# A change to a kernel

A Trainium2 kernel in raw Bass. Each change is traced through the code before it is run; then its result is given, and at the end why.

## The inputs

The reference program's inputs, by name, type and shape:

~~~text
L0_attn_x: float32 [4, 1024, 256]
L0_attn_W_qkv: float32 [768, 256]
L0_attn_W_out: float32 [256, 256]
L0_ffn_shared_w1: float32 [1024, 256]
L0_ffn_shared_b1: float32 [1024]
L0_ffn_shared_w2: float32 [256, 1024]
L0_ffn_shared_b2: float32 [256]
L0_ffn_router_w: float32 [8, 256]
L0_ffn_router_b: float32 [8]
L0_ffn_spec_w1: float32 [8, 1024, 256]
L0_ffn_spec_b1: float32 [8, 1024]
L0_ffn_spec_w2: float32 [8, 256, 1024]
L0_ffn_spec_b2: float32 [8, 256]
~~~

## The kernel

This version passes the check below. Parts that the changes do not touch are left out, as marked.

~~~python
from contextlib import ExitStack, contextmanager
import concourse.bass as bass
from concourse import mybir
F32 = mybir.dt.float32
I32 = mybir.dt.int32
HALF = mybir.dt.bfloat16
ALU = mybir.AluOpType
ACT = mybir.ActivationFunctionType
X = mybir.AxisListType.X
P = 128
B, T, D = 4, 1024, 256
N_TOK = B * T
HEADS, HD = 16, 16
BUCKET = 64
FF = 1024
EXPERTS = 8
TOP = 2
KC = D // P
FC = FF // P
TILES = N_TOK // P
BT = T // P
GH = P // HD
CW = P + GH
NW = CW + GH
TILE = 2 * P
SLOT_TILES = TOP * N_TOK // TILE + EXPERTS - 1
SLOTS = SLOT_TILES * TILE
SHARED = N_TOK // TILE
REGION = 13424
HEAD = 8
TAIL = HEAD + SLOT_TILES
N_FFN = SHARED + SLOT_TILES
EW = 2 * KC * FF
ALL_W = (EXPERTS + 1) * EW
W_CHUNKS = TILES
CHUNK = ALL_W // W_CHUNKS
NEG = -0.5
EPS = 1e-5
A_LAG = 5
GROUP = 4
GROUPS = TILES // GROUP
IN_YO = TILES - GROUP
OFFSET = 2
GUARD = 1e-6 * HD ** 0.5
C_ID = 0
C_MASK = C_ID + P
C_TRI = C_MASK + CW
C_ONE = C_TRI + P
C_REV = C_ONE + P
C_SEG = C_REV + EXPERTS
C_THR = C_SEG + EXPERTS * TILES
C_J = C_THR + TILES // 2
C_NEG = C_J + SLOT_TILES
C_RB = C_NEG + 1
C_N = C_RB + EXPERTS
def build(nc, xT_d, x_d, wqkv_d, wout_d, ffn_d, b1_d, b2_d, rw_d, const_d, out_d):
    with ExitStack() as ctx:
        def sb(name, shape, dt):
            return ctx.enter_context(nc.sbuf_tensor(name, shape, dt))
        def sem(name):
            return ctx.enter_context(nc.semaphore(name))
        def sems(name, n):
            return [sem(f"{name}{i}") for i in range(n)]
        res_d = nc.dram_tensor("residual_rows", (N_TOK, D), F32, kind="Internal").ap()
        tok_d = nc.dram_tensor("token_rows_split", (N_TOK, 2 * D), HALF, kind="Internal").ap()
        slot_d = nc.dram_tensor("slot_rows_split", (SLOTS, 2 * D), HALF, kind="Internal").ap()
        ytok_d = nc.dram_tensor("shared_out_rows", (N_TOK, D), F32, kind="Internal").ap()
        yslot_d = nc.dram_tensor("slot_out_rows", (SLOTS, D), F32, kind="Internal").ap()
        W = sb("weights", [P, 2 * ALL_W], HALF)
        const = sb("const", [P, C_N], F32)
        ident_h = sb("ident_h", [P, P], HALF)
        b1 = sb("b1", [P, (EXPERTS + 1) * FC], F32)
        b2s = sb("b2_shared", [P, D], F32)
        rw = sb("rw", [P, KC, EXPERTS], F32)
        zero = sb("zero", [P, SLOTS * 2 * D // (TILES * P)], HALF)
        logits = sb("logits", [P, TILES, EXPERTS], F32)
        gate = sb("gate", [P, TOP, TILES], F32)
# ... lines 78 to 83 left out
        mask = const[:, C_MASK:C_MASK + CW]
        region = sb("region", [P, REGION], F32)
        at = {"A": 0, "B": 0}
        def carve(stage, cols, dt=F32):
            n = cols if dt is not HALF else cols // 2
            v = region[:, at[stage]:at[stage] + n]
            at[stage] += n
            assert at[stage] <= REGION, at
            return v if dt is F32 else v.bitcast(dt)
        xT = [carve("A", KC * TILE).rearrange("p (c n) -> p c n", c=KC) for _ in range(2)]
        xr = [carve("A", D) for _ in range(4)]
        stage = [carve("A", CHUNK) for _ in range(2)]
        wqkv = [carve("A", KC * 3 * D, HALF).rearrange("p (c n) -> p c n", c=KC) for _ in range(2)]
        wout = carve("A", KC * D).rearrange("p (c n) -> p c n", c=KC)
        xs = [carve("A", 2 * KC * P, HALF).rearrange("p (k n) -> p k n", k=2 * KC) for _ in range(2)]
        qs = carve("A", D)
        eq = [carve("A", D) for _ in range(2)]
        ek = [carve("A", D) for _ in range(2)]
        x2 = [carve("A", D) for _ in range(2)]
        x2s = [carve("A", 2 * D, HALF) for _ in range(2)]
        x2b = [carve("A", D) for _ in range(2)]
        r_at = at["A"]
        vx = [carve("A", KC * CW).rearrange("p (g n) -> p g n", g=KC) for _ in range(2)]
        qT = [carve("A", D) for _ in range(2)]
        mc = [carve("A", KC * NW).rearrange("p (g n) -> p g n", g=KC) for _ in range(2)]
        attn_at = at["A"]
        attn = [carve("A", D) for _ in range(2)]
        attnT = [carve("A", D) for _ in range(2)]
        s = [carve("A", D) for _ in range(2)]
        x2T = carve("A", D)
        qmax = carve("A", HEADS)
        den = carve("A", HEADS)
        rden = carve("A", HEADS)
        stats = carve("A", 6)
        mv = [carve("A", 2) for _ in range(2)]
        ve = [carve("A", 1) for _ in range(2)]
        rstd = [carve("A", 1) for _ in range(2)]
        wqkv_f = region[:, attn_at:attn_at + KC * 3 * D].rearrange("p (c n) -> p c n", c=KC)
        n_te = TILES * EXPERTS
        r_tmp = [region[:, r_at + i * n_te:r_at + (i + 1) * n_te] for i in range(8)]
        rows = [carve("B", 2 * 2 * D, HALF).rearrange("p (h n) -> p h n", h=2) for _ in range(2)]
        XT = [carve("B", 4 * TILE, HALF).rearrange("p (k h n) -> p k h n", k=4, h=2) for _ in range(2)]
        hf = [carve("B", 2 * TILE) for _ in range(2)]
        hh = carve("B", FC * TILE, HALF).rearrange("p (f n) -> p f n", f=FC)
        hl = carve("B", FC * TILE, HALF).rearrange("p (f n) -> p f n", f=FC)
        yo = [carve("B", 2 * D).rearrange("p (h n) -> p h n", h=2) for _ in range(2)]
        b2 = [carve("B", D) for _ in range(2)]
        res = [carve("B", 2 * D).rearrange("p (h n) -> p h n", h=2) for _ in range(2)]
        sc_at = at["B"]
        spare = zero[:, 0:2 * TOP * D].bitcast(F32)
        g1 = [carve("B", D) for _ in range(2 * GROUP - 1)] + [spare[:, 0:D]]
# ... lines 135 to 140 left out
        idx = [carve("B", TOP * GROUP).bitcast(I32) for _ in range(4)]
        sc = [region[:, sc_at + i * GROUP * D:sc_at + (i + 1) * GROUP * D].bitcast(HALF)
              .rearrange("p (t n) -> p t n", t=GROUP) for i in range(4)]
        assert r_at >= sc_at + 2 * GROUP * D and at["A"] >= r_at + 8 * n_te
        bank = [ctx.enter_context(nc.psum_tensor(f"bank{i}", [P, 512], F32)) for i in range(8)]
        Q, KV, EQT, CTX, NUM, ATT, WO, X2B = bank
        ctx_ps = CTX[:, 0:KC * CW].rearrange("p (g n) -> p g n", g=KC)
        num_ps = NUM[:, 0:KC * NW].rearrange("p (g n) -> p g n", g=KC)
        H = bank[0:4]
        Y = bank[4:6]
        TB = [b[:, :].bitcast(HALF)[:, 0:4 * P] for b in bank[6:8]]
        PRE, TOT = bank[4], bank[5]
        s_const, s_wq, s_w0, ld_b2s = sem("s_const"), sem("s_wq"), sem("s_w0"), sem("ld_b2s")
        s_init, s_wqh, s_passed = sem("s_init"), sem("s_wqh"), sem("s_passed")
        ld_xT, ld_xr, ld_w = sems("ld_xT", 2), sems("ld_xr", 4), sems("ld_w", 2)
        st_res, st_rows, st_zero = sems("st_res", 2), sems("st_rows", 2), sem("st_zero")
        s_q, s_kv, s_eqT, s_ctx = sem("s_q"), sem("s_kv"), sem("s_eqT"), sem("s_ctx")
        s_num, s_attnT, s_wo = sem("s_num"), sem("s_attnT"), sem("s_wo")
        s_x2T, s_lg = sem("s_x2T"), sem("s_lg")
        s_qmax, s_qsub, s_mask, s_den, s_attn = sem("s_qmax"), sem("s_qsub"), sem("s_mask"), sem("s_den"), sem("s_attn")
        s_res, s_st, s_mv, s_x2, s_lgo = sem("s_res"), sem("s_st"), sem("s_mv"), sem("s_x2"), sem("s_lgo")
        s_expk, s_vc, s_expq, s_qTe = sem("s_expk"), sem("s_vc"), sem("s_expq"), sem("s_qTe")
        s_aTe, s_x2Te, s_xh, s_x2h, s_wh = sem("s_aTe"), sem("s_x2Te"), sem("s_xh"), sem("s_x2h"), sem("s_wh")
        s_wl, s_ve, s_rstd, s_x2l, s_xl, s_x2b = (
            sem("s_wl"), sem("s_ve"), sem("s_rstd"), sem("s_x2l"), sem("s_xl"), sem("s_x2b"))
        s_r, s_rexp, s_rsub, s_hot, s_rank, s_ranked, s_slots, s_experts = (
            sem("s_r"), sem("s_rexp"), sem("s_rsub"), sem("s_hot"), sem("s_rank"), sem("s_ranked"),
            sem("s_slots"), sem("s_experts"))
        ld_rows, ld_b2, ld_res, st_y = sems("ld_rows", 2), sems("ld_b2", 2), sems("ld_res", 2), sems("st_y", 2)
        ld_sc, st_sc = sems("ld_sc", 4), sems("st_sc", 4)
        ld_acc, ld_g, st_out = sems("ld_acc", 2 * GROUP), sems("ld_g", 2 * GROUP), sems("st_out", 2 * GROUP)
        s_T, s_h, s_y = sem("s_T"), sem("s_h"), sem("s_y")
        s_XT, s_g, s_hh = sem("s_XT"), sem("s_g"), sem("s_hh")
        s_lo, s_yo = sem("s_lo"), sem("s_yo")
        s_idx, s_cadd, s_cst, s_cmv = sem("s_idx"), sem("s_cadd"), sem("s_cst"), sem("s_cmv")
        s_cfin, s_cve, s_crstd = sem("s_cfin"), sem("s_cve"), sem("s_crstd")
        def sums(c):
            return acc[c % (2 * GROUP)] if c < IN_YO else yo[(SLOT_TILES + c // 2) % 2][:, c % 2, :]
        def normalised_at(c):
            first_ = c // GROUP * GROUP - GROUP
            return [first_ + q for q in ((), (0,), (1,), (2, 3))[c % GROUP]] if 0 <= first_ < TILES else []
        block = ctx.enter_context(nc.Block())
        def wait(eng, semaphore, n, alone=False):
            if not isinstance(n, int) or n > 0:
                eng.wait_ge(semaphore, n)
            if not isinstance(n, int) and (alone or eng.engine == mybir.EngineType.Pool):
                eng.sem_inc(s_passed, 1)
        def live(t, lag, n=TILES):
            return not isinstance(t, int) or 0 <= t - lag < n
        @contextmanager
        def loop(eng, start, end, by):
            with eng.Fori(0, (end - start) // by) as n:
                yield n * by + start
        def steps_A(eng, step):
            for t in range(BT - 1):
                step(t, t)
            with loop(eng, BT - 1, TILES - 1, BT) as t0:
                for j in range(BT):
                    step(t0 + j, (BT - 1 + j) % BT)
            for t in range(TILES - 1, TILES + A_LAG):
                step(t, t % BT)
        def half_of(k):
            return (k // 2) % 2
        def loads(t, k, per, more):
            return (t - k) * (16 // per) + (k // per + more) * 16
        def one(view, i):
            return view[i] if isinstance(i, int) else view[bass.ds(i, 1)].rearrange("a p n -> p (a n)")
        def w_part(t, part):
            return W[:, part * ALL_W + t * CHUNK:part * ALL_W + (t + 1) * CHUNK] if isinstance(t, int) else \
                W[:, bass.ds(t * CHUNK + part * ALL_W, CHUNK)]
        tok_v = tok_d.rearrange("(t p) n -> t p n", p=P)
# ... lines 212 to 215 left out
        def ffn_tiles(eng, tile, first, before_slots=lambda: None):
            first(tile)
            with loop(eng, 3, HEAD, 2) as i0:
                for j in range(2):
                    tile(i0 + j, (3 + j) % 2, None)
            if HEAD % 2 == 0:
                tile(HEAD - 1, 1, None)
            before_slots()
            with loop(eng, HEAD, TAIL - 1, 2) as i0:
                for j in range(2):
                    tile(i0 + j, (HEAD + j) % 2, i0 + (j - HEAD))
            tile(TAIL - 1, (TAIL - 1) % 2, SLOT_TILES - 1)
        def tail_tiles(eng, tile):
            pairs = (N_FFN - 1 - TAIL) // 2
            for i in range(TAIL, N_FFN - 1 - 2 * pairs):
                tile(i, i % 2, True)
            with loop(eng, N_FFN - 1 - 2 * pairs, N_FFN - 1, 2) as i0:
                for j in range(2):
                    tile(i0 + j, (N_FFN - 1 + j) % 2, True)
            tile(N_FFN - 1, (N_FFN - 1) % 2, False)
        @block.sync
        def _(sp):
            sp.dma_start(wqkv_f, wqkv_d).then_inc(s_wq, 16)
            sp.dma_start(xT[0], xT_d[:, :, 0:TILE]).then_inc(ld_xT[0], 16)
            sp.dma_start(const[:], const_d).then_inc(s_const, 16)
            sp.dma_start(b2s[:], b2_d[EXPERTS:EXPERTS + 1, :].rearrange("a n -> (a n)").partition_broadcast(P))\
                .then_inc(ld_b2s, 16)
            sp.dma_start(wout, wout_d).then_inc(s_w0, 16)
            sp.dma_start(rw[:], rw_d).then_inc(s_w0, 16)
            sp.dma_start(b1[:], b1_d).then_inc(s_w0, 16)
            sp.dma_start(stage[0], ffn_d[0]).then_inc(ld_w[0], 16)
            zero_v = slot_d.rearrange("s n -> (s n)").rearrange("(t p m) -> t p m", t=TILES, p=P)
            def step(t, k):
                if live(t, 0):
                    wait(sp, s_res, t - 3)
                    sp.dma_start(xr[k % 4], one(x_v, t)).then_inc(ld_xr[k % 4], 16)
                if k % 2 == 0 and live(t, -2) and (isinstance(t, int) or k < BT - 2):
                    wait(sp, s_xl, t)
                    src = xT_d[:, :, (t + 2) * P:(t + 4) * P] if isinstance(t, int) else \
                        xT_d[:, :, bass.ds((t + 2) * P, TILE)]
                    sp.dma_start(xT[half_of(k + 2)], src).then_inc(ld_xT[half_of(k + 2)], 16)
                if not isinstance(t, int) and k == BT - 2:
                    wait(sp, s_xl, t, alone=True)
                    sp.dma_start(xT[0], xT_d[:, :, bass.ds((t + 2) * P, TILE)]).then_inc(ld_xT[0], 16)
                if live(t, 4):
                    wait(sp, s_x2l, t - 3)
                    sp.dma_start(one(tok_v, t - 4), x2s[k % 2]).then_inc(st_rows[k % 2], 16)
                    wait(sp, s_x2b, t - 3)
                    sp.dma_start(one(res_v, t - 4), x2b[k % 2]).then_inc(st_res[k % 2], 16)
                if live(t, 0):
                    if k == 0 and isinstance(t, int):
                        sp.wait_ge(s_init, 3)
                    sp.dma_start(one(zero_v, t), zero[:]).then_inc(st_zero, 16)
                if live(t, -1):
                    wait(sp, s_wl, t)
                    sp.dma_start(stage[(k + 1) % 2], one(ffn_d, t + 1)).then_inc(ld_w[(k + 1) % 2], 16)
            def tiles_of(view):
                return view.rearrange("(t h p) n -> t p h n", h=2, p=P)
            ffn_tok, ffn_slot, res_t = tiles_of(tok_d), tiles_of(slot_d), tiles_of(res_d)
            sc_v = tok_d.rearrange("(g t p) n -> g p t n", t=GROUP, p=P)
            y_tok, y_slot = tiles_of(ytok_d), tiles_of(yslot_d)
            def of(view, i):
                return view[i] if isinstance(i, int) else view[bass.ds(i, 1)].rearrange("a p h n -> p (a h) n")
            def load_rows(i, p, view, j):
                wait(sp, s_T, 2 * (i - 1))
                sp.dma_start(rows[p], of(view, j)).then_inc(ld_rows[p], 16)
# ... lines 282 to 298 left out
            def load_addend(i, p, n, j):
                if n is None:
                    sp.dma_start(res[j % 2], res_t[j]).then_inc(ld_res[j % 2], 16)
                else:
                    e = sp.value_load(expert_i[0:1, n:n + 1] if isinstance(n, int) else expert_i[0:1, bass.ds(n, 1)],
                                      min_val=0, max_val=EXPERTS - 1)
                    b = (p - HEAD) % 2
                    sp.dma_start(b2[b], b2_d[bass.ds(e, 1), :].rearrange("a n -> (a n)").partition_broadcast(P))\
                        .then_inc(ld_b2[b], 16)
            def store_y(i, p, view, j):
                wait(sp, s_yo, 2 * (i + 1))
                sp.dma_start(of(view, j), yo[p]).then_inc(st_y[p], 16)
            for i in range(2):
                load_addend(i, i, None, i)
            def load_sc(g):
                wait(sp, st_sc[g % 4], 16 * TOP * GROUP * (g // 4))
                sp.dma_start(sc[g % 4], sc_v[g]).then_inc(ld_sc[g % 4], 16)
            def head(i, p):
                load_rows(i + 2, p, ffn_tok, i + 2)
                store_y(i, p, y_tok, i)
                load_addend(i + 2, p, None, i + 2)
# ... lines 320 to 329 left out
            def load_acc(c):
                i = c // 2 + (SLOT_TILES if c // 2 >= HEAD else 0)
                wait(sp, st_y[i % 2], 16 * (i // 2 + 1))
                wait(sp, st_out[c % (2 * GROUP)], 16 * (c // (2 * GROUP)))
                sp.dma_start(acc[c % (2 * GROUP)], yt_v[c]).then_inc(ld_acc[c % (2 * GROUP)], 16)
# ... lines 335 to 361 left out
            def store_out(c):
                wait(sp, s_cfin, c + 1)
                sp.dma_start(out_v[c], sums(c)).then_inc(st_out[c % (2 * GROUP)], 16)
# ... lines 365 to 388 left out
        def _(pe):
            terms = [(0, 0), (0, 1), (1, 0)]
            def context(u, k, r):
                n = 2 * u + r
                wait(pe, s_mask, n + 1)
                if r == 0:
                    wait(pe, s_expk, u + 1)
                    wait(pe, s_vc, u + 1)
                rows_ = slice(BUCKET * r, BUCKET * (r + 1))
                for g in range(KC):
                    mm = pe.matmul(ctx_ps[:, g, :], ek[k % 2][rows_, g * P:(g + 1) * P], vx[k % 2][rows_, g, :],
                                   start=(k == 0 and r == 0 and g == 0), stop=(k == BT - 1 and r == 1),
                                   skip_group_check=True)
                mm.then_inc(s_ctx, 1)
            def project(out, k, lo, hi):
                for n, (xp, wp) in enumerate(terms):
                    for c in range(KC):
                        mm = pe.matmul(out, xs[k % 2][:, xp * KC + c, :], wqkv[wp][:, c, lo:hi],
                                       start=(n == 0 and c == 0), stop=(n == len(terms) - 1 and c == KC - 1))
                return mm
            def turn_x2(t, k):
                if live(t, 4):
                    wait(pe, s_x2, t - 3)
                    wait(pe, s_lgo, t - 4)
                    for g in range(KC):
                        mm = pe.transpose(X2B[:, g * P:(g + 1) * P], x2[k % 2][:, g * P:(g + 1) * P], ident)
                    mm.then_inc(s_x2T, 1)
            def step(t, k):
                if live(t, 1):
                    context(t - 1, (k - 1) % BT, 0)
                    wait(pe, s_expq, t)
                    wait(pe, s_qTe, t - 1)
                    for g in range(KC):
                        mm = pe.transpose(EQT[:, g * P:(g + 1) * P], eq[(k - 1) % 2][:, g * P:(g + 1) * P], ident)
                    mm.then_inc(s_eqT, 1)
                if live(t, 2):
                    wait(pe, s_attn, t - 1)
                    wait(pe, s_aTe, t - 2)
                    for g in range(KC):
                        mm = pe.transpose(ATT[:, g * P:(g + 1) * P], attn[k % 2][:, g * P:(g + 1) * P], ident)
                    mm.then_inc(s_attnT, 1)
                if live(t, 5):
                    wait(pe, s_x2Te, t - 4)
                    for g in range(KC):
                        mm = pe.matmul(X2B[:, D:D + EXPERTS], x2T[:, g * P:(g + 1) * P], rw[:, g, :],
                                       start=(g == 0), stop=(g == KC - 1))
                    mm.then_inc(s_lg, 1)
                if live(t, 0):
                    wait(pe, s_xl, t + 1)
                    wait(pe, s_qsub, t)
                    project(Q[:, 0:D], k, 0, D).then_inc(s_q, 1)
                    wait(pe, s_vc, t)
                    if k == 0 and isinstance(t, int):
                        pe.wait_ge(s_init, 2)
                    project(KV[:, :], k, D, 3 * D).then_inc(s_kv, 1)
                    turn_x2(t, k)
                if live(t, 1):
                    wait(pe, s_qTe, t)
                    wait(pe, s_attn, t - 1)
                    for r in range(2):
                        wait(pe, s_mask, 2 * (t - 1) + r + 1)
                        for g in range(KC):
                            o = g * P + BUCKET * r
                            mm = pe.matmul(num_ps[BUCKET * r:BUCKET * (r + 1), g, :],
                                           qT[(k - 1) % 2][:, o:o + BUCKET], mc[r][:, g, :], start=True, stop=True)
                    mm.then_inc(s_num, 1)
                    context(t - 1, (k - 1) % BT, 1)
                if live(t, 2):
                    if k == 2 and isinstance(t, int):
                        pe.wait_ge(s_w0, 48)
                    wait(pe, s_aTe, t - 1)
                    wait(pe, s_res, t - 2)
                    for g in range(KC):
                        mm = pe.matmul(WO[:, 0:D], attnT[k % 2][:, g * P:(g + 1) * P], wout[:, g, :],
                                       start=(g == 0), stop=(g == KC - 1))
                    mm.then_inc(s_wo, 1)
                if not live(t, 0):
                    turn_x2(t, k)
            pe.wait_ge(s_const, 16)
            pe.wait_ge(s_init, 1)
            steps_A(pe, step)
            def turn(i, p):
                wait(pe, s_XT, 2 * i)
                wait(pe, ld_rows[p], 8 * (i - p) + 16)
                for h in range(2):
                    for k in range(4):
                        mm = pe.transpose(TB[h][:, k * P:(k + 1) * P], rows[p][:, h, k * P:(k + 1) * P], ident_h[:])
                    mm.then_inc(s_T, 1)
            def tile(i, p, n, more=True, ranks=False):
                if n is None:
                    base = EXPERTS * EW
                else:
                    e = pe.value_load(expert_i[0:1, n:n + 1] if isinstance(n, int) else expert_i[0:1, bass.ds(n, 1)],
                                      min_val=0, max_val=EXPERTS - 1)
                    base = pe.snap(e * EW)
                def weights(o, width):
                    return W[:, base + o:base + o + width] if n is None else W[:, bass.ds(base + o, width)]
                wait(pe, s_XT, 2 * i + 2)
                for f in range(FC):
                    wait(pe, s_g, 8 * i + f - 3)
                    for m, (part, xpart) in enumerate(terms):
                        for c in range(KC):
                            mm = pe.matmul(H[f % 4][:, 0:TILE], weights(part * ALL_W + c * FF + f * P, P),
                                           XT[p][:, xpart * KC + c].rearrange("p h n -> p (h n)"),
                                           start=(m == 0 and c == 0), stop=(m == len(terms) - 1 and c == KC - 1))
                    mm.then_inc(s_h, 1)
                    if ranks and f == FC // 2:
                        pe.wait_ge(s_hot, 1)
                        pe.matmul(PRE[:, 0:n_te], const[:, C_TRI:C_TRI + P], r_tmp[0], start=True, stop=True)
                        pe.matmul(TOT[:, 0:n_te], const[:, C_ONE:C_ONE + P], r_tmp[0], start=True, stop=True)\
                            .then_inc(s_rank, 1)
                wait(pe, s_yo, 2 * i)
                late = isinstance(i, int) and i == HEAD - 1
                if more and not late:
                    turn(i + 1, 1 - p)
                if ranks:
                    pe.wait_ge(s_ranked, 1)
                for f in range(FC):
                    if f % 2 == 0:
                        wait(pe, s_lo, 4 * i + f // 2 + 1)
                    for part, src in ((0, hh), (1, hh), (0, hl)):
                        w2 = weights(part * ALL_W + KC * FF + f * D, D)
                        for h in range(2):
                            mm = pe.matmul(Y[h][:, 0:D], src[:, f, h * P:(h + 1) * P], w2,
                                           start=(f == 0 and part == 0 and src is hh),
                                           stop=(f == FC - 1 and src is hl))
                mm.then_inc(s_y, 1)
                if late:
                    turn(i + 1, 1 - p)
            def first(tile):
                pe.wait_ge(s_lgo, TILES)
                turn(0, 0)
                pe.wait_ge(s_wl, W_CHUNKS)
                tile(0, 0, None, ranks=True)
                tile(1, 1, None)
                tile(2, 0, None)
# ... lines 525 to 527 left out
        def _(act):
            def split_x(t, k):
                wait(act, ld_xT[half_of(k)], loads(t, k, 4, 1))
                wait(act, s_kv, t - 1)
                act.activation(xs[k % 2][:, 0:KC, :], xT[half_of(k)][:, :, (k % 2) * P:(k % 2 + 1) * P], ACT.Copy)\
                    .then_inc(s_xh, 1)
            def take_x2T(t):
                if live(t, 4):
                    wait(act, s_x2T, t - 3)
                    wait(act, s_lg, t - 4)
                    act.activation(x2T, X2B[:, 0:D], ACT.Copy).then_inc(s_x2Te, 1)
            def step(t, k):
                if live(t, 1):
                    wait(act, s_eqT, t)
                    wait(act, s_num, t - 2)
                    act.activation(qT[(k - 1) % 2], EQT[:, 0:D], ACT.Copy).then_inc(s_qTe, 1)
                if live(t, 2):
                    wait(act, s_attnT, t - 1)
                    wait(act, s_wo, t - 3)
                    act.activation(attnT[k % 2], ATT[:, 0:D], ACT.Copy).then_inc(s_aTe, 1)
                if live(t, -1):
                    split_x(t + 1, (k + 1) % BT if isinstance(t, int) else k + 1)
                if live(t, 0):
                    wait(act, s_qsub, t + 1)
                    wait(act, s_eqT, t - 1)
                    act.activation(eq[k % 2], qs, ACT.Exp).then_inc(s_expq, 1)
                if not live(t, 0):
                    take_x2T(t)
                if live(t, 3):
                    wait(act, s_x2, t - 2)
                    wait(act, st_rows[(k + 1) % 2], loads(t, k, 2, -2 + k % 2))
                    act.activation(x2s[(k + 1) % 2][:, 0:D], x2[(k + 1) % 2], ACT.Copy).then_inc(s_x2h, 1)
                if live(t, 0):
                    wait(act, s_kv, t + 1)
                    wait(act, s_ctx, 2 * (t - 1))
                    act.activation(ek[k % 2], KV[:, 0:D], ACT.Exp).then_inc(s_expk, 1)
                    act.activation(vx[k % 2][:, :, 0:P], KV[:, D:2 * D].rearrange("p (g n) -> p g n", g=KC),
                                   ACT.Copy).then_inc(s_vc, 1)
                if live(t, 0):
                    take_x2T(t)
                if live(t, 0):
                    wait(act, ld_w[k % 2], loads(t, k, 2, 1))
                    act.activation(w_part(t, 0), stage[k % 2], ACT.Copy).then_inc(s_wh, 1)
            split_x(0, 0)
            act.wait_ge(s_wq, 16)
            act.activation(wqkv[0][:, :, D:3 * D], wqkv_f[:, :, D:3 * D], ACT.Copy).then_inc(s_wqh, 1)
            steps_A(act, step)
            act.wait_ge(s_rsub, 1)
            act.activation(r_tmp[1], r_tmp[0], ACT.Exp).then_inc(s_rexp, 1)
            def evacuate(i, p):
                for h in range(2):
                    wait(act, s_T, 2 * i + h + 1)
                    act.activation(XT[p][:, :, h, :], TB[h].rearrange("p (k n) -> p k n", k=4), ACT.Copy)\
                        .then_inc(s_XT, 1)
            def high(i, g):
                wait(act, s_g, 8 * i + 2 * g + 2)
                if g == 0:
                    wait(act, s_y, i)
                act.activation(hh[:, 2 * g:2 * g + 2].rearrange("p f n -> p (f n)"), hf[g % 2], ACT.Copy)\
                    .then_inc(s_hh, 1)
            def tile(i, p, n, more=True):
                if n is not None:
                    e = act.value_load(expert_i[0:1, n:n + 1] if isinstance(n, int) else expert_i[0:1, bass.ds(n, 1)],
                                       min_val=0, max_val=EXPERTS - 1)
                for f in range(FC):
# ... lines 593 to 596 left out
                    act.activation(hf[f // 2 % 2][:, f % 2 * TILE:(f % 2 + 1) * TILE], H[f % 4][:, 0:TILE],
                                   ACT.Gelu_apprx_tanh, bias=bias).then_inc(s_g, 1)
                    if f % 2 == 0 and f:
                        high(i, f // 2 - 1)
                high(i, FC // 2 - 1)
                if more:
                    evacuate(i + 1, 1 - p)
            def first(tile):
                act.wait_ge(s_lgo, TILES)
                act.wait_ge(s_wl, W_CHUNKS)
                evacuate(0, 0)
                tile(0, 0, None)
                tile(1, 1, None)
                tile(2, 0, None)
# ... lines 611 to 613 left out
        def _(dve):
            def context_before(k, r):
                if k == 0 and r == 0:
                    dve.memset(mc[0][:, :, 0:CW], 0.0).then_inc(s_mask, 1)
                else:
                    dve.tensor_tensor(mc[r][:, :, 0:CW], ctx_ps, mask.unsqueeze(1).to_broadcast([P, KC, CW]),
                                      ALU.mult).then_inc(s_mask, 1)
            def heads(ap):
                return ap.rearrange("p (h d) -> p h d", d=HD)
            def by_chunk(ap):
                return ap.rearrange("p (g h) -> p g h", g=KC)
            def step(t, k):
                if live(t, 1):
# ... lines 627 to 632 left out
                if live(t, 0):
# ... lines 634 to 636 left out
                    wait(dve, s_expq, t)
                    dve.tensor_tensor(heads(qs), heads(Q[:, 0:D]), qmax.unsqueeze(2).to_broadcast([P, HEADS, HD]),
                                      ALU.subtract).then_inc(s_qsub, 1)
                if live(t, 5):
                    wait(dve, s_lg, t - 4)
                    row = logits[:, t - 5, :] if isinstance(t, int) else \
                        logits[:, bass.ds(t - 5, 1), :].rearrange("p a e -> p (a e)")
                    dve.tensor_tensor(row, X2B[:, D:D + EXPERTS], const[:, C_RB:C_RB + EXPERTS], ALU.add)\
                        .then_inc(s_lgo, 1)
                if live(t, 3):
                    o = (k + 1) % 2
                    wait(dve, s_rstd, t - 2)
                    wait(dve, s_x2l, t - 4)
                    wait(dve, s_x2b, t - 4)
                    wait(dve, s_x2T, t - 4)
                    dve.tensor_scalar(x2[o], s[o], mv[o][:, 0:1], rstd[o], ALU.subtract, ALU.mult).then_inc(s_x2, 1)
                if live(t, 1):
                    wait(dve, s_num, t)
                    dve.tensor_copy(by_chunk(rden), num_ps[:, :, CW:NW]).then_inc(s_den, 1)
                    wait(dve, s_den, 3 * (t - 1) + 1)
                    dve.tensor_tensor(by_chunk(den), num_ps[:, :, P:CW], by_chunk(rden), ALU.max).then_inc(s_den, 1)
                    wait(dve, s_den, 3 * (t - 1) + 2)
                    dve.reciprocal(rden, den).then_inc(s_den, 1)
                if live(t, 0):
                    wait(dve, s_ctx, 2 * t)
                    wait(dve, s_num, t)
                    context_before(k, 0)
                if live(t, 1):
                    wait(dve, s_den, 3 * (t - 1) + 3)
# ... lines 666 to 670 left out
                if live(t, 2):
                    wait(dve, s_wo, t - 1)
                    wait(dve, ld_xr[(k - 2) % 4], loads(t, k, 4, 1 if k % 4 >= 2 else 0))
                    dve.tensor_tensor(s[k % 2], WO[:, 0:D], xr[(k - 2) % 4], ALU.add).then_inc(s_res, 1)
                    wait(dve, s_res, t - 1)
                    dve.bn_stats(stats, s[k % 2]).then_inc(s_st, 1)
# ... lines 677 to 683 left out
            dve.wait_ge(s_r, 1)
            dve.tensor_tensor(wqkv[1][:, :, 0:D], wqkv_f[:, :, 0:D], wqkv[0][:, :, 0:D], ALU.subtract).then_inc(s_init, 1)
            dve.wait_ge(s_wqh, 1)
            dve.tensor_tensor(wqkv[1][:, :, D:3 * D], wqkv_f[:, :, D:3 * D], wqkv[0][:, :, D:3 * D], ALU.subtract)\
                .then_inc(s_init, 1)
            dve.wait_ge(s_const, 16)
            for j in range(2):
                for g in range(KC):
                    dve.tensor_scalar(mc[j][:, g, CW:NW], mask[:, P:CW], GUARD, None, ALU.mult)
            dve.tensor_copy(ident_h[:], ident)
            dve.memset(zero[:], 0.0).then_inc(s_init, 1)
            steps_A(dve, step)
            done = [1]
            def then(ins):
                done[0] += 1
                ins.then_inc(s_r, 1)
                dve.wait_ge(s_r, done[0])
            def te(ap):
                return ap.rearrange("p (t e) -> p t e", e=EXPERTS)
            def et(ap):
                return ap.rearrange("p (e t) -> p e t", t=TILES)
            def over_e(ap):
                return ap.unsqueeze(2).to_broadcast([P, TILES, EXPERTS])
            col = [small[:, i * TILES:(i + 1) * TILES] for i in range(8)]
            top1, top2, first_, inv, summed = col[0:5]
            rev = const[:, C_REV:C_REV + EXPERTS].unsqueeze(1).to_broadcast([P, TILES, EXPERTS])
            prob, hot1, hot2, tmp = r_tmp[1], r_tmp[2], r_tmp[3], r_tmp[4]
            def router_softmax():
                dve.wait_ge(s_rexp, 1)
                then(dve.tensor_reduce(summed, te(prob), X, ALU.add))
                then(dve.reciprocal(inv, summed))
                then(dve.tensor_tensor(te(prob), te(prob), over_e(inv), ALU.mult))
            def pick(top, hot):
                then(dve.tensor_reduce(top, te(prob), X, ALU.max))
                then(dve.tensor_tensor(te(tmp), te(prob), over_e(top), ALU.is_equal))
                then(dve.tensor_tensor(te(tmp), te(tmp), rev, ALU.mult))
                then(dve.tensor_reduce(first_, te(tmp), X, ALU.max))
                then(dve.tensor_tensor(te(hot), rev, over_e(first_), ALU.is_equal))
            def pick_first():
                pick(top1, hot1)
                then(dve.scalar_tensor_tensor(prob, hot1, -2.0, prob, ALU.mult, ALU.add))
            def pick_second():
                pick(top2, hot2)
                dve.tensor_tensor(r_tmp[0], hot1, hot2, ALU.add).then_inc(s_hot, 1)
            def gates():
                then(dve.tensor_tensor(summed, top1, top2, ALU.add))
                then(dve.reciprocal(inv, summed))
                then(dve.tensor_tensor(gate[:, 0, :], top1, inv, ALU.mult))
                then(dve.tensor_tensor(gate[:, 1, :], top2, inv, ALU.mult))
            tot, upto, excl = r_tmp[5], r_tmp[6], r_tmp[7]
            def ranks():
                dve.wait_ge(s_rank, 1)
                then(dve.tensor_copy(et(tot), TOT[:, 0:n_te].rearrange("p (t e) -> p e t", e=EXPERTS)))
                dve.tensor_copy(tmp, PRE[:, 0:n_te]).then_inc(s_ranked, 1)
            n_e, end_e, base_e = col[5][:, 0:EXPERTS], col[6][:, 0:EXPERTS], col[7][:, 0:EXPERTS]
            def count():
                then(dve.tensor_tensor_scan(upto, const[:, C_SEG:C_SEG + n_te], tot, 0.0, ALU.mult, ALU.add))
                then(dve.tensor_tensor(excl, upto, tot, ALU.subtract))
                nthr = TILES // 2
                over = tot[:, 0:EXPERTS * nthr].rearrange("p (e j) -> p e j", j=nthr)
                then(dve.tensor_tensor(over, et(upto)[:, :, TILES - 1].unsqueeze(2).to_broadcast([P, EXPERTS, nthr]),
                                       const[:, C_THR:C_THR + nthr].unsqueeze(1).to_broadcast([P, EXPERTS, nthr]),
                                       ALU.is_gt))
                then(dve.tensor_reduce(n_e, over, X, ALU.add))
            def place():
                then(dve.tensor_tensor_scan(end_e, const[:, C_ONE:C_ONE + EXPERTS], n_e, 0.0, ALU.mult, ALU.add))
                then(dve.tensor_tensor(base_e, end_e, n_e, ALU.subtract))
                then(dve.tensor_scalar(base_e, base_e, float(TILE), None, ALU.mult))
                then(dve.tensor_tensor(et(excl), et(excl), base_e.unsqueeze(2).to_broadcast([P, EXPERTS, TILES]),
                                       ALU.add))
                dve.wait_ge(s_ranked, 1)
                then(dve.tensor_tensor(te(tmp), te(tmp), excl.rearrange("p (e t) -> p t e", t=TILES), ALU.add))
                for j, hot in enumerate((hot1, hot2)):
                    then(dve.tensor_tensor(hot, hot, tmp, ALU.mult))
                    then(dve.tensor_reduce(slot_f[:, :, j], te(hot), X, ALU.add))
                dve.tensor_copy(slot_i[:].rearrange("p t j -> p (t j)"), slot_f[:].rearrange("p t j -> p (t j)"))\
                    .then_inc(s_slots, 1)
            def experts():
                for lo in range(0, SLOT_TILES, TILES):
                    n = min(TILES, SLOT_TILES - lo)
                    a = te(small[:, 8 * TILES:8 * TILES + n_te])[:, 0:n, :]
                    then(dve.tensor_tensor(a, end_e.unsqueeze(1).to_broadcast([P, n, EXPERTS]),
                                           const[:, C_J + lo:C_J + lo + n].unsqueeze(2)
                                           .to_broadcast([P, n, EXPERTS]), ALU.is_le))
                    then(dve.tensor_reduce(expert_f[:, lo:lo + n], a, X, ALU.add))
                then(dve.tensor_scalar(expert_f[:], expert_f[:], float(EXPERTS - 1), None, ALU.min))
                dve.tensor_copy(expert_i[:], expert_f[:]).then_inc(s_experts, 1)
            def low(i, g):
                wait(dve, s_hh, 4 * i + g + 1)
                dve.tensor_tensor(hl[:, 2 * g:2 * g + 2].rearrange("p f n -> p (f n)"), hf[g % 2],
                                  hh[:, 2 * g:2 * g + 2].rearrange("p f n -> p (f n)"), ALU.subtract)\
                    .then_inc(s_lo, 1)
            def outputs(i, p, n, a):
                wait(dve, s_y, i + 1)
                wait(dve, st_y[p], 8 * (i - p))
                if n is None:
                    wait(dve, ld_res[a[0]], a[1])
                    for h in range(2):
                        dve.tensor_tensor(yo[p][:, h, :], Y[h][:, 0:D], res[a[0]][:, h, :], ALU.add).then_inc(s_yo, 1)
                else:
                    b = (p - HEAD) % 2
                    wait(dve, ld_b2[b], 8 * (n - b) + 16)
                    for h in range(2):
                        dve.tensor_tensor(yo[p][:, h, :], Y[h][:, 0:D], b2[b], ALU.add).then_inc(s_yo, 1)
            def combine(c):
# ... lines 789 to 813 left out
                for o in normalised_at(c):
                    wait(dve, s_crstd, o // GROUP + 1)
                    dve.tensor_scalar(sums(o), sums(o), cmv[:, o % (2 * GROUP), 0:1],
                                      crstd[o // GROUP % 2][:, o % GROUP:o % GROUP + 1],
                                      ALU.subtract, ALU.mult).then_inc(s_cfin, 1)
            def tile(i, p, n, c0=None, between={}):
                for g in range(4):
# ... lines 821 to 831 left out
            def first(tile):
                dve.wait_ge(s_lgo, TILES)
                then(dve.tensor_reduce(top1, logits[:], X, ALU.max))
                dve.tensor_tensor(te(r_tmp[0]), logits[:], over_e(top1), ALU.subtract).then_inc(s_rsub, 1)
                router_softmax()
                pick_first()
                pick_second()
                tile(0, 0, None, between={1: (ranks,), 2: (count,), 3: (place,)})
                tile(1, 1, None, between={3: (experts,)})
                tile(2, 0, None)
# ... lines 842 to 848 left out
        def _(pool):
            neg = const[:, C_NEG:C_NEG + 1]
            def split_x(t, k):
                wait(pool, s_xh, t + 1)
                pool.tensor_tensor(xs[k % 2][:, KC:2 * KC, :], xT[half_of(k)][:, :, (k % 2) * P:(k % 2 + 1) * P],
                                   xs[k % 2][:, 0:KC, :], ALU.subtract).then_inc(s_xl, 1)
            def low_weights(t, k):
                wait(pool, s_wh, t + 1)
                pool.tensor_tensor(w_part(t, 1), stage[k % 2], w_part(t, 0), ALU.subtract).then_inc(s_wl, 1)
            def step(t, k):
                if live(t, 3):
                    wait(pool, s_ve, t - 2)
                    wait(pool, s_x2, t - 4)
                    pool.tensor_tensor(rstd[(k + 1) % 2], ve[(k + 1) % 2], neg, ALU.pow).then_inc(s_rstd, 1)
                if live(t, -1):
                    split_x(t + 1, (k + 1) % BT if isinstance(t, int) else k + 1)
                if live(t, 1):
                    low_weights(t - 1, k - 1)
                if live(t, 3):
                    o = (k + 1) % 2
                    wait(pool, s_x2h, t - 2)
                    pool.tensor_tensor(x2s[o][:, D:2 * D], x2[o], x2s[o][:, 0:D], ALU.subtract).then_inc(s_x2l, 1)
                    wait(pool, st_res[o], loads(t, k, 2, -2 + k % 2))
                    pool.tensor_tensor(x2b[o], x2[o], b2s[:], ALU.add).then_inc(s_x2b, 1)
            split_x(0, 0)
            pool.wait_ge(s_const, 16)
            pool.wait_ge(ld_b2s, 16)
            steps_A(pool, step)
            def copy_index(n, g, j):
                src = slot_i[:, GROUP * g:GROUP * (g + 1), :] if isinstance(g, int) else \
                    slot_i[:, bass.ds(g * GROUP, GROUP), :]
                pool.tensor_copy(idx[j], src.rearrange("p t j -> p (t j)")).then_inc(s_idx, 1)
                wait(pool, s_idx, n)
            def scatter(g, j):
                wait(pool, ld_sc[j], 4 * (g - j) + 16)
                copy_index(g + 1, g, j)
                for t in range(GROUP):
                    for k in range(TOP):
                        pool.indirect_dma_start(slot_d, bass.IndirectOffsetOnAxis(ap=idx[j][:, TOP * t + k:TOP * t + k + 1], axis=0),
                                                sc[j][:, t, :], None).then_inc(st_sc[j], 16)
            pool.wait_ge(s_slots, 1)
            pool.wait_ge(st_zero, 16 * TILES)
            with loop(pool, 0, GROUPS, 4) as g0:
                for j in range(4):
                    scatter(g0 + j, j)
            for p in range(2):
                pool.wait_ge(st_y[p], 16 * ((TAIL + 1 - p) // 2))
            for q in range(4):
                pool.wait_ge(st_sc[q], 16 * TOP * TILES // 4)
            def gather(m, j):
                copy_index(GROUPS + 1 + m, m, j)
                for q in range(GROUP):
                    c = m * GROUP + q
                    b = j * GROUP + q
                    wait(pool, s_cadd, 2 * (c - 2 * GROUP + 1))
                    for k, g in enumerate((g1, g2)):
                        pool.indirect_dma_start(g[b], None, yslot_d,
                                                bass.IndirectOffsetOnAxis(ap=idx[j][:, TOP * q + k:TOP * q + k + 1], axis=0))\
                            .then_inc(ld_g[b], 16)
            def inverse_deviation(m, j):
                wait(pool, s_cve, m + 1)
                pool.tensor_tensor(crstd[j], cve[j], neg.to_broadcast([P, GROUP]), ALU.pow).then_inc(s_crstd, 1)
            gather(0, 0)
            gather(1, 1)
            inverse_deviation(0, 0)
            with loop(pool, 2, GROUPS, 2) as m0:
                for j in range(2):
                    gather(m0 + j, j)
                    inverse_deviation(m0 + (j - 1), 1 - j)
            inverse_deviation(GROUPS - 1, 1)
def kernel(**inputs):
# ... lines 920 to 923 left out
    def chunks(m):
        return np.ascontiguousarray(m.reshape(-1, P, m.shape[1]).transpose(1, 0, 2))
# ... lines 926 to 939 left out
    const[:, C_REV:C_REV + EXPERTS] = EXPERTS - np.arange(EXPERTS)
    const[:, C_SEG:C_SEG + len(n)] = n % TILES != 0
    const[:, C_THR:C_THR + TILES // 2] = TILE * np.arange(TILES // 2)
    const[:, C_J:C_J + SLOT_TILES] = np.arange(SLOT_TILES)
# ... lines 944 to 952 left out
    args = [nc.dram_tensor(f"in_{k}", v.shape, F32, kind="ExternalInput").ap() for k, v in arrays.items()]
    out = nc.dram_tensor("out", (N_TOK, D), F32, kind="ExternalOutput").ap()
# ... lines 955 to 958 left out
~~~

## The check

Each version is built for the chip and then run in the instruction-level simulator with its race detector on. The run must end, and the outputs must be finite and agree with the reference within bounds. A version can fail by a data race, a semaphore race, a deadlock, NaN or inf, wrong values, a read of memory that it has not written, or a refusal by the build. The simulator fills memory that was never written with NaN and refuses most reads of bytes that still belong to an earlier tile.

## Change 1, to the kernel above

~~~diff
--- before.py
+++ after.py
@@ -94,11 +94,12 @@
         xr = [carve("A", D) for _ in range(4)]
         stage = [carve("A", CHUNK) for _ in range(2)]
         wqkv = [carve("A", KC * 3 * D, HALF).rearrange("p (c n) -> p c n", c=KC) for _ in range(2)]
-        wout = carve("A", KC * D).rearrange("p (c n) -> p c n", c=KC)
+        wout = [carve("A", KC * D, HALF).rearrange("p (c n) -> p c n", c=KC) for _ in range(2)]
         xs = [carve("A", 2 * KC * P, HALF).rearrange("p (k n) -> p k n", k=2 * KC) for _ in range(2)]
         qs = carve("A", D)
         eq = [carve("A", D) for _ in range(2)]
         ek = [carve("A", D) for _ in range(2)]
+        wout_f = region[:, at["A"]:at["A"] + KC * D].rearrange("p (c n) -> p c n", c=KC)
         x2 = [carve("A", D) for _ in range(2)]
         x2s = [carve("A", 2 * D, HALF) for _ in range(2)]
         x2b = [carve("A", D) for _ in range(2)]
@@ -108,7 +109,7 @@
         mc = [carve("A", KC * NW).rearrange("p (g n) -> p g n", g=KC) for _ in range(2)]
         attn_at = at["A"]
         attn = [carve("A", D) for _ in range(2)]
-        attnT = [carve("A", D) for _ in range(2)]
+        attnT = [carve("A", 2 * D, HALF).rearrange("p (k n) -> p k n", k=2) for _ in range(2)]
         s = [carve("A", D) for _ in range(2)]
         x2T = carve("A", D)
         qmax = carve("A", HEADS)
@@ -151,7 +152,8 @@
         TB = [b[:, :].bitcast(HALF)[:, 0:4 * P] for b in bank[6:8]]
         PRE, TOT = bank[4], bank[5]
         s_const, s_wq, s_w0, ld_b2s = sem("s_const"), sem("s_wq"), sem("s_w0"), sem("ld_b2s")
-        s_init, s_wqh, s_passed = sem("s_init"), sem("s_wqh"), sem("s_passed")
+        s_init, s_wqh, s_woh, s_wol, s_passed = (
+            sem("s_init"), sem("s_wqh"), sem("s_woh"), sem("s_wol"), sem("s_passed"))
         ld_xT, ld_xr, ld_w = sems("ld_xT", 2), sems("ld_xr", 4), sems("ld_w", 2)
         st_res, st_rows, st_zero = sems("st_res", 2), sems("st_rows", 2), sem("st_zero")
         s_q, s_kv, s_eqT, s_ctx = sem("s_q"), sem("s_kv"), sem("s_eqT"), sem("s_ctx")
@@ -159,6 +161,7 @@
         s_x2T, s_lg = sem("s_x2T"), sem("s_lg")
         s_qmax, s_qsub, s_mask, s_den, s_attn = sem("s_qmax"), sem("s_qsub"), sem("s_mask"), sem("s_den"), sem("s_attn")
         s_res, s_st, s_mv, s_x2, s_lgo = sem("s_res"), sem("s_st"), sem("s_mv"), sem("s_x2"), sem("s_lgo")
+        s_aTl = sem("s_aTl")
         s_expk, s_vc, s_expq, s_qTe = sem("s_expk"), sem("s_vc"), sem("s_expq"), sem("s_qTe")
         s_aTe, s_x2Te, s_xh, s_x2h, s_wh = sem("s_aTe"), sem("s_x2Te"), sem("s_xh"), sem("s_x2h"), sem("s_wh")
         s_wl, s_ve, s_rstd, s_x2l, s_xl, s_x2b = (
@@ -240,7 +243,7 @@
             sp.dma_start(const[:], const_d).then_inc(s_const, 16)
             sp.dma_start(b2s[:], b2_d[EXPERTS:EXPERTS + 1, :].rearrange("a n -> (a n)").partition_broadcast(P))\
                 .then_inc(ld_b2s, 16)
-            sp.dma_start(wout, wout_d).then_inc(s_w0, 16)
+            sp.dma_start(wout_f, wout_d).then_inc(s_w0, 16)
             sp.dma_start(rw[:], rw_d).then_inc(s_w0, 16)
             sp.dma_start(b1[:], b1_d).then_inc(s_w0, 16)
             sp.dma_start(stage[0], ffn_d[0]).then_inc(ld_w[0], 16)
@@ -423,7 +426,7 @@
                     mm.then_inc(s_eqT, 1)
                 if live(t, 2):
                     wait(pe, s_attn, t - 1)
-                    wait(pe, s_aTe, t - 2)
+                    wait(pe, s_aTl, t - 2)
                     for g in range(KC):
                         mm = pe.transpose(ATT[:, g * P:(g + 1) * P], attn[k % 2][:, g * P:(g + 1) * P], ident)
                     mm.then_inc(s_attnT, 1)
@@ -456,11 +459,13 @@
                 if live(t, 2):
                     if k == 2 and isinstance(t, int):
                         pe.wait_ge(s_w0, 48)
-                    wait(pe, s_aTe, t - 1)
+                        pe.wait_ge(s_wol, 1)
+                    wait(pe, s_aTl, t - 1)
                     wait(pe, s_res, t - 2)
-                    for g in range(KC):
-                        mm = pe.matmul(WO[:, 0:D], attnT[k % 2][:, g * P:(g + 1) * P], wout[:, g, :],
-                                       start=(g == 0), stop=(g == KC - 1))
+                    for n, (ap, wp) in enumerate(terms):
+                        for g in range(KC):
+                            mm = pe.matmul(WO[:, 0:D], attnT[k % 2][:, ap, g * P:(g + 1) * P], wout[wp][:, g, :],
+                                           start=(n == 0 and g == 0), stop=(n == len(terms) - 1 and g == KC - 1))
                     mm.then_inc(s_wo, 1)
                 if not live(t, 0):
                     turn_x2(t, k)
@@ -544,7 +549,7 @@
                 if live(t, 2):
                     wait(act, s_attnT, t - 1)
                     wait(act, s_wo, t - 3)
-                    act.activation(attnT[k % 2], ATT[:, 0:D], ACT.Copy).then_inc(s_aTe, 1)
+                    act.activation(attnT[k % 2][:, 0, :], ATT[:, 0:D], ACT.Copy).then_inc(s_aTe, 1)
                 if live(t, -1):
                     split_x(t + 1, (k + 1) % BT if isinstance(t, int) else k + 1)
                 if live(t, 0):
@@ -565,6 +570,9 @@
                                    ACT.Copy).then_inc(s_vc, 1)
                 if live(t, 0):
                     take_x2T(t)
+                if k == 0 and isinstance(t, int):
+                    act.wait_ge(s_w0, 48)
+                    act.activation(wout[0], wout_f, ACT.Copy).then_inc(s_woh, 1)
                 if live(t, 0):
                     wait(act, ld_w[k % 2], loads(t, k, 2, 1))
                     act.activation(w_part(t, 0), stage[k % 2], ACT.Copy).then_inc(s_wh, 1)
@@ -646,10 +654,16 @@
                 if live(t, 3):
                     o = (k + 1) % 2
                     wait(dve, s_rstd, t - 2)
+                    if k == 3 and isinstance(t, int):
+                        dve.wait_ge(s_wol, 1)
                     wait(dve, s_x2l, t - 4)
                     wait(dve, s_x2b, t - 4)
                     wait(dve, s_x2T, t - 4)
                     dve.tensor_scalar(x2[o], s[o], mv[o][:, 0:1], rstd[o], ALU.subtract, ALU.mult).then_inc(s_x2, 1)
+                if live(t, 2):
+                    wait(dve, s_aTe, t - 1)
+                    dve.tensor_tensor(attnT[k % 2][:, 1, :], ATT[:, 0:D], attnT[k % 2][:, 0, :], ALU.subtract)\
+                        .then_inc(s_aTl, 1)
                 if live(t, 1):
                     wait(dve, s_num, t)
                     dve.tensor_copy(by_chunk(rden), num_ps[:, :, CW:NW]).then_inc(s_den, 1)
@@ -862,6 +876,9 @@
                     pool.tensor_tensor(rstd[(k + 1) % 2], ve[(k + 1) % 2], neg, ALU.pow).then_inc(s_rstd, 1)
                 if live(t, -1):
                     split_x(t + 1, (k + 1) % BT if isinstance(t, int) else k + 1)
+                if k == 1 and isinstance(t, int):
+                    pool.wait_ge(s_woh, 1)
+                    pool.tensor_tensor(wout[1], wout_f, wout[0], ALU.subtract).then_inc(s_wol, 1)
                 if live(t, 1):
                     low_weights(t - 1, k - 1)
                 if live(t, 3):
~~~

### Trace

1. Hunks in order.
- `wout` becomes two HALF buffers (high, low).
- `wout_f` is an uncarved F32 view of 512 columns starting where `x2` is carved next.
- `attnT[i]` becomes HALF with two parts of 256.
- Semaphores `s_woh`, `s_wol` and `s_aTl` are added.
- The SP load of wout goes to `wout_f`.
- PE: the ATT transpose waits on `s_aTl` instead of `s_aTe`. The WO matmul waits `s_wol` at k == 2 and `s_aTl` t-1, and runs three terms over two chunks.
- ACT: the attnT copy writes part 0. At k == 0 with an integer t, `wout_f` is copied to `wout[0]`.
- DVE: a `s_wol` wait is added at k == 3, and a subtraction from bank ATT into attnT part 1.
- Pool: at k == 1 with an integer t, `wout[1] = wout_f - wout[0]`.

2. Space. Old `wout` took KC*D = 512 columns; the new pair takes 2*256 = 512. Old `attnT` took 2*256; the new one is 2*D HALF, so 256 F32 columns each, again 512. `attn_at` and `r_at` do not move, and `wqkv_f` (1536 columns) still covers attn, attnT and s exactly. No growth.

3. Alias. `wout_f` covers 512 columns, exactly `x2[0]` and `x2[1]`. Can x2 be written before the split has read `wout_f`? The first x2 write is DVE step 3, which waits `dve.wait_ge(s_wol, 1)`. Pool raises `s_wol` after its own read and after `pool.wait_ge(s_woh, 1)`, so both early reads are done. The later x2 writes of DVE follow that wait. The first pass is sound.

4. Startup of the weights. ACT step 0 waits `s_w0` 48, which is all three DMAs of 16, so `wout_f` has landed. Pool step 1 reads `wout[0]` after `s_woh`. PE step 2 waits `s_wol` 1 before its first WO matmul. Every byte is written before it is read. Pool in step 1 first needs split_x(2), whose `s_xh` 3 comes from ACT step 1; that needs `s_eqT` 1 from PE step 1. PE needs `s_wol` only in step 2, so no cycle arises there.

5. Could the new DVE wait deadlock in the steady state? At t = 10, DVE waits `s_aTe` 9. ACT step 10 gives it after `s_attnT` 9, from the PE transpose early in step 10. That transpose waits `s_attn` 9 and `s_aTl` 8, both due from DVE step 9 (the attn lines are left out). PE then projects Q and KV, does NUM and reaches WO, where `s_aTl` 9 comes from DVE step 10, ahead of DVE's `s_num` work. DVE's wait for `s_num` 10 follows the subtraction, and PE's num needs nothing after it. No cycle in the printed lines.

6. Reuse of attnT and ATT. ACT writes part 0 after `s_wo` t-3, so tile t-4 (same parity as t-2) has been multiplied. That multiplication waited on the `s_aTl` for the tile, so DVE had read part 0. DVE writes part 1 only after `s_aTe` t-1, which carries the same `s_wo` fact. PE overwrites ATT after `s_aTl` t-2, following both readers of tile t-3. ACT and DVE read bank ATT one after the other by `s_aTe`. The PSUM collision that the Trainium skill's PSUM page describes, two engines in one bank and quadrant at once, does not happen.

7. Operand legality. Both WO operands are HALF, with 128 contraction rows and 256 output columns in one bank. `start` is set only at n == 0, g == 0. Pool touches SBUF only. No refusal is visible.

8. How often do the new guards fire? `steps_A` runs t = 0..6 as integers with k = t, then a runtime loop from 7 to 30, where t is not an int. It then runs `for t in range(TILES - 1, TILES + A_LAG): step(t, t % BT)`, t = 31..36, with k = 7, 0, 1, 2, 3, 4. At t = 32, k is 0 and t is an int.

9. Which guards does the epilogue reach?
- PE's k == 2 guard sits inside `live(t, 2)`; at t = 34, 32 < 32 is false, so it is skipped.
- DVE's k == 3 guard sits inside `live(t, 3)`; at t = 35 it is skipped likewise.
- ACT's `if k == 0 and isinstance(t, int):` stands alone, outside any `live`. It fires again at t = 32.
- Pool's `if k == 1 and isinstance(t, int):` also stands alone and fires again at t = 33.

10. What does ACT do at t = 32? `act.wait_ge(s_w0, 48)` is met at once. The activation reads `wout_f`, which by now holds x2 of recent tiles, and rewrites `wout[0]`. PE still has WO for tile 30 (step 32) and tile 31 (step 33).

11. Is the rewrite ordered against WO for tile 30? ACT's last relevant wait is `wait(act, s_x2, t - 2)` = 30, which is x2 of tile 29. On DVE that instruction precedes the step-32 subtraction raising `s_aTl` to 31. PE's WO for tile 30 waits for `s_aTl` 31 and then reads `wout[0]`. ACT waits for no `s_wo` 31 before the copy, and PE waits for no second `s_woh`. The write of `wout[0]` and the read by PE are unordered: a data race, present whatever the timing.

12. More of the same. ACT's copy reads `x2[0]`, which DVE rewrites for tile 30 in step 33; its waits (`s_rstd` 31, `s_x2l` 29, `s_x2b` 29, `s_x2T` 29) do not name the copy. At t = 33 Pool passes `s_woh` 1 on the old count and rewrites `wout[1]` while PE may be reading it for WO of tile 31.

13. Values as well. ACT issues the t = 32 copy ahead of the t = 33 attnT copy, and WO of tile 31 follows the latter through `s_aTe` and `s_aTl`. That tile multiplies by x2 data instead of the weights, so its result is wrong in any case.

14. Weighing. The early pipeline holds through tile 29. The repeated split in the epilogue gives unordered accesses to `wout[0]`, `wout[1]` and x2, and then wrong rows. The race detector is on during the run and would meet the conflict before any output is compared, so a data race is expected first, with wrong values as the runner-up.

Verdict before the run: it fails with a data race (chance of passing: 2 in 100).

### Result

The version failed with a data race.

~~~text
RaceCondition: Single-core race (core 0)
READ(region) without proper synchronization with prior op WRITE(region) which is Activation instruction #285, but this READ is only synchronized with Activation instructions through #284.
Prior Instruction I-5019 : ACT Activation wait:S[s_w0]>=48 out=[dt.bfloat16@region_set+11776:[[26848, 128], [1, 512]]] in=[dt.float32@region_set+8192:[[13424, 128], [1, 512]], 0, 1, 0] func=ActivationFunctionType.Copy  update:S[s_woh]++1
Current Instruction I-7866 :  PL TensorTensor wait:S[s_woh]>=1 out=[dt.bfloat16@region_set+12288:[[26848, 128], [1, 512]]] in=[dt.float32@region_set+8192:[[13424, 128], [1, 512]], dt.bfloat16@region_set+11776:[[26848, 128], [1, 512]]] op=AluOpType.subtract  update:S[s_wol]++1
~~~

## Trying a fix

Steps 9 and 12 found it: both unguarded splits fire again. I-7866 is Pool's repeat at t = 33, passing `s_woh` 1 on the old count while reading `wout[0]`, written by Activation #285 (I-5019) at t = 32. Both guards need `live(t, 0)`, since a second split must not happen.

~~~diff
--- before.py
+++ after.py
@@ -571,5 +571,5 @@
                 if live(t, 0):
                     take_x2T(t)
-                if k == 0 and isinstance(t, int):
+                if live(t, 0) and k == 0 and isinstance(t, int):
                     act.wait_ge(s_w0, 48)
                     act.activation(wout[0], wout_f, ACT.Copy).then_inc(s_woh, 1)
@@ -877,5 +877,5 @@
                 if live(t, -1):
                     split_x(t + 1, (k + 1) % BT if isinstance(t, int) else k + 1)
-                if k == 1 and isinstance(t, int):
+                if live(t, 0) and k == 1 and isinstance(t, int):
                     pool.wait_ge(s_woh, 1)
                     pool.tensor_tensor(wout[1], wout_f, wout[0], ALU.subtract).then_inc(s_wol, 1)
~~~

`live(t, 0)` is true at t = 0 and 1 and false at 32 and 33, so each split runs once; `s_woh` and `s_wol` end at 1, which every waiter asks for. The early copies still precede the first WO and x2 writes. No space or bank moves. The remaining risk is a fault hidden behind this one: the attnT handover around left-out DVE lines, or accuracy of the three-term product. Both look sound, so a pass is likely. Chance of passing: 90 in 100.

The patched version passed the check.

The pass confirms that confining both splits to the live tiles removes the reported race and that no further fault shows in the simulator; the patched version was not run on a chip. It cures the fault: each split now runs once. No wait is added and nothing of the change is given up. The hunks ran together, so neither is proven alone. The PE and DVE guards already sit inside `live`, so no other place needs mending.

## Why change 1 failed

The rule comes from the code's semaphores and the message: a wait for at least a count covers only the increments that this count requires, so a wait for 1 does not place the waiter after the work that a second increment reports. Here nothing else orders Pool's repeat after ACT's second copy, or that copy after Pool's repeat. Before the change one SP load outside `steps_A` filled `wout`, and no step rewrote it.

A chip would be harmed (not run): `wout_f` then holds x2 rows, and WO of tile 31 multiplies by wrong weights.

The trace in hindsight. The forecast before the run was right. Steps 8 and 9 decided it, and step 12 named the stale pass of `s_woh` 1, though not the reported pair, Pool's read of `wout[0]` against ACT's write.

Step 11 is false: "The write of `wout[0]` and the read by PE are unordered". At t = 32 `take_x2T` precedes the copy and waits `s_x2T` 29. PE raises that from `turn_x2`, issued after WO of tile 30, so ACT's write is ordered after that read. Step 10's "PE still has WO for tile 30 (step 32)" is false at the copy for the same reason. Tile 31's WO comes after the copy, as step 13 has it.

Step 12's PE and DVE pairs are not in the message; they rest on the code alone, and in part on left-out DVE lines. Step 5 rests partly on left-out DVE lines. The pass of the patched version bears out the early pipeline.

To carry over. When one-time setup is added to a pipelined step under a guard on the index modulo the period, list every call that satisfies it, epilogue included, and check whether a `live` test encloses it. A wait for count 1 does not cover the work behind a second increment; that work needs another order, either before or after the waiter's access.
